# A change to a kernel

A Trainium2 kernel in raw Bass. Each change is traced through the code before it is run; then its result is given, and at the end why.

## The inputs

From the reference program:

~~~python
kernel_name = 'mk_gnn_resnorm_d2_gnn_r32_7be6f5'
~~~

The reference program's inputs, by name, type and shape:

~~~text
x: float32 [50000, 128]
src: int32 [50000]
dst: int32 [50000]
edge_attr_128: float32 [50000, 128]
L0_gnn_Wm1: float32 [256, 256]
L0_gnn_bm1: float32 [256]
L0_gnn_Wm2: float32 [256, 128]
L0_gnn_bm2: float32 [128]
L0_gnn_Wn: float32 [256, 128]
L0_gnn_bn: float32 [128]
L1_gnn_WQ: float32 [128, 128]
L1_gnn_WK: float32 [128, 128]
L1_gnn_WV: float32 [128, 128]
L1_gnn_WE: float32 [128, 128]
L1_gnn_gamma1: float32 [128]
L1_gnn_beta1: float32 [128]
L1_gnn_gamma2: float32 [128]
L1_gnn_beta2: float32 [128]
L1_gnn_W1: float32 [128, 256]
L1_gnn_b1: float32 [256]
L1_gnn_W2: float32 [256, 128]
L1_gnn_b2: float32 [128]
~~~

## The kernel

This version passes the check below. Parts that the changes do not touch are left out, as marked.

~~~python
from contextlib import ExitStack
import concourse.bass as bass
from concourse import mybir
F32 = mybir.dt.float32
I32 = mybir.dt.int32
ALU = mybir.AluOpType
ACT = mybir.ActivationFunctionType
AX = mybir.AxisListType
P = 128
D = 128
ROWS = 8
BLOCK = P * ROWS
HALF = BLOCK // 2
TILES = 4
GROUP = P * TILES
SPANS = (1, 2, 2, 3)
FIRST = (0, 1, 3, 5)
# ... lines 18 to 24 stand in the diff
DH = D // HEADS
AT = D + HEADS
LN_EPS = 1e-5
BN_EPS = 1e-5
ATTN_EPS = 1e-6
CLIP = 5.0
def rows_of(table, first, n=BLOCK, rows=ROWS):
    return table[bass.ds(first, n), :].rearrange("(p r) c -> p (r c)", r=rows)
def window_of(table, base, j):
    return table[bass.ds(base, SPANS[j] * P), :].rearrange("(p c) f -> p (c f)", c=SPANS[j])
def chunks_of(j):
    return slice(FIRST[j], FIRST[j] + SPANS[j])
def parts_of(n):
    whole = n - n % 16
    return [(a, b) for a, b in ((0, whole), (whole, n)) if b > a]
def loop(eng, first, end):
    if end > first:
        yield first
    if end > first + 1:
        with eng.Fori(first + 1, end) as i:
            yield i
def gate(g, eng):
    eng.sem_inc(g.gates[eng.engine], 1)
class Graph:
    def __init__(self, nc, ctx, args):
        self.nc = nc
        self.x = args["x"]
        self.src = args["src"]
        self.dst = args["dst"]
        self.edge_attr_128 = args["edge_attr_128"]
        self.L0_gnn_Wm1 = args["L0_gnn_Wm1"]
        self.L0_gnn_bm1 = args["L0_gnn_bm1"]
        self.L0_gnn_Wm2 = args["L0_gnn_Wm2"]
        self.L0_gnn_bm2 = args["L0_gnn_bm2"]
        self.L0_gnn_Wn = args["L0_gnn_Wn"]
        self.L0_gnn_bn = args["L0_gnn_bn"]
        self.L1_gnn_WQ = args["L1_gnn_WQ"]
        self.L1_gnn_WK = args["L1_gnn_WK"]
        self.L1_gnn_WV = args["L1_gnn_WV"]
        self.L1_gnn_WE = args["L1_gnn_WE"]
        self.L1_gnn_gamma1 = args["L1_gnn_gamma1"]
        self.L1_gnn_beta1 = args["L1_gnn_beta1"]
        self.L1_gnn_gamma2 = args["L1_gnn_gamma2"]
        self.L1_gnn_beta2 = args["L1_gnn_beta2"]
        self.L1_gnn_W1 = args["L1_gnn_W1"]
        self.L1_gnn_b1 = args["L1_gnn_b1"]
        self.L1_gnn_W2 = args["L1_gnn_W2"]
        self.L1_gnn_b2 = args["L1_gnn_b2"]
        self.out = args["out"]
        self.N = self.x.shape[0]
        self.E = self.src.shape[0]
        self.BLOCKS = -(-self.N // BLOCK)
        self.GROUPS = -(-self.E // GROUP)
        self.NP = self.BLOCKS * BLOCK
        self.EP = self.GROUPS * GROUP
        self.QUARTER = self.GROUPS * P
        self.TAIL_PARTS = (self.N - (self.BLOCKS - 1) * BLOCK) // ROWS
        self.RESIDENT = min(34, self.BLOCKS - 3)
        self.TAIL_EDGES = self.E - 3 * self.QUARTER - (self.GROUPS - 2) * P
        self.FILL_ROW = self.N
        self.SPARE_ROWS = self.NP
        assert self.N % ROWS == 0 and self.BLOCKS % 2 == 1 and self.BLOCKS > 2
        assert self.GROUPS == 2 * self.BLOCKS and 0 < self.TAIL_EDGES < P
        assert self.FILL_ROW < self.NP and self.N >= WINDOW
        def dram(name, shape, dt=F32):
            return nc.dram_tensor(name, shape, dt)
        self.gates = {eng.engine: ctx.enter_context(nc.semaphore(f"gate{n}"))
                      for n, eng in enumerate((nc.gpsimd, nc.sync, nc.vector))}
        self.sums = [dram(f"sums{t}", (self.NP + GROUP, D)) for t in range(2)]
        self.attn_sums = dram("attn_sums", (self.NP + GROUP, AT))
        self.x1_table = dram("x1_table", (self.NP, D))
        self.turned_table = dram("turned_table", (self.BLOCKS * P, BLOCK))
        self.offset_table = dram("offset_table", (self.EP,), I32)
        self.base_table = dram("base_table", (self.GROUPS * TILES,), I32)
        def sb(name, shape, dt=F32):
            return ctx.enter_context(nc.sbuf_tensor(name, shape, dt))
        self.ident = sb("ident", [P, P])
        self.Wm1_sb = sb("Wm1_sb", [P, 2, 2 * D])
        self.Wm2n_sb = sb("Wm2n_sb", [P, 2, D])
        self.Wna_sb = sb("Wna_sb", [P, D])
# ... lines 105 to 606 left out
def load_windows(g, s, sp, runs, i, b, table, windows):
    sp.wait_ge(s["target_rows_picked"][b], i + runs)
    gate(g, sp)
    for j in PICKED:
# ... lines 611 to 626 left out
def find_target_rows(g, s, dve, runs, i, b, offsets, target_row):
    dve.wait_ge(s["offsets_loaded"][b], (i + runs) * 16 + 16)
    dve.wait_ge(s["target_rows_picked"][b], i + runs)
    for streams in ALIKE:
        some = [j for j in streams if j in PICKED]
# ... lines 632 to 666 left out
def pass_messages(g, s, k, table, zeros=None):
    nc = g.nc
    PAIRS = g.GROUPS // 2
    runs = k * PAIRS
    with ExitStack() as ctx:
# ... lines 672 to 702 left out
        def _(pool):
# ... lines 704 to 713 left out
            in_its_form(
# ... lines 715 to 717 left out
                lambda eng: gather_and_add_windows(
                    g, s, eng, runs,
                    lambda b, j: [source(b, j), target(b, j)] if j in FETCHED else [source(b, j)],
# ... lines 721 to 742 left out
        def _(pe):
# ... lines 744 to 791 left out
            def pick_targets(i, b, tiles):
                if tiles[0] == 0:
                    pe.wait_ge(s["turn_copied"][1], (i + runs) * 2 + b)
                    pe.wait_ge(s["target_rows_found"][b], i + runs + 1)
                    pe.wait_ge(s["windows_loaded"][b], (i + runs + 1) * 16 * len(PICKED))
                for j in tiles:
                    to = ps_turn[1][:, j * P:(j + 1) * P]
                    if j in FETCHED:
                        mm = pe.transpose(to, gathered[b][1][:, j, :], g.ident[:, :])
                        continue
                    for c in range(SPANS[j]):
                        mm = pe.matmul(to, windows[b][:, FIRST[j] + c, :], target_row[b][:, FIRST[j] + c, :],
                                       start=(c == 0), stop=(c == SPANS[j] - 1))
                if tiles[-1] == TILES - 1:
                    mm.then_inc(s["target_rows_picked"][b], 1)
            def sum_windows(i, b):
                n = (i + runs) * 2 + b
                pe.wait_ge(s["messages_ready"], n + 1)
                pe.wait_ge(s["spread_ready"][b], i + runs + 1)
                pe.wait_ge(s["result_ready"][1 - b], i + runs + b)
                for j in halves[0] + halves[1]:
                    u, at = place_of(j)
                    for c in range(SPANS[j]):
                        mm = pe.matmul(ps_sum[u][:, (at + c) * D:(at + c + 1) * D], spread[b][:, FIRST[j] + c, :],
                                       messages[:, j, :], start=True, stop=True)
                mm.then_inc(s["combined"], 1)
            def windowed(pe):
                def step(i, b, last):
                    then = (i + b, 1 - b)
                    first_layer(i, b)
                    if not last:
                        turn_sources(*then)
                        pick_targets(*then, [0])
                    second_layer(i, b)
                    if not last:
                        pick_targets(*then, [1, 2, 3])
                    sum_windows(i, b)
                turn_sources(0, 0)
                pick_targets(0, 0, [0, 1, 2, 3])
                for i in loop(pe, 0, PAIRS - 1):
                    step(i, 0, False)
                    step(i, 1, False)
                step(PAIRS - 1, 0, False)
                step(PAIRS - 1, 1, True)
            in_its_form(g, pe, general, windowed)
        @block.scalar
        def _(act):
            def copy_sources(i, b):
                act.wait_ge(s["ends_turned"][0], (i + runs) * 2 + b + 1)
                act.activation(turned[0][:, :], ps_turn[0][:, :], ACT.Relu if k else ACT.Copy
                               ).then_inc(s["turn_copied"][0], 1)
            def next_numbers(i, b):
                act.copy(numbers[b][:, :], g.gather_rows[:, bass.ds(i * 2 + (b + 2), 1), :]
                         .rearrange("p a t -> p (a t)")).then_inc(s["numbers_ready"][b], 1)
            def first_hidden(i, b):
                act.wait_ge(s["hidden_summed"][0], (i + runs) * 2 + b + 1)
                act.activation(hidden[0][:, :], ps_hidden[0][:, :], ACT.Relu,
                               bias=g.bm1_col[:, 0:1]).then_inc(s["hidden_ready"][0], 1)
            def copy_result(i, b):
                wait_for_scatters(s, act, b, i + runs)
                if k == 0:
                    act.wait_ge(s["rows_found"], i * 2 + b + 1)
                act.copy(targets_to[b][:, :], g.scatter_rows[:, bass.ds(i * 2 + b, 1), :]
                         .rearrange("p a t -> p (a t)"))
                act.wait_ge(s["combined"], (i + runs) * 2 + b + 1)
                act.copy(result[b][:, :, :].rearrange("p j c -> p (j c)"),
                         ps_sum[0][:, :]).then_inc(s["result_ready"][b], 1)
            def copy_window_sums(i, b):
                wait_for_scatters(s, act, b, i + runs)
                act.wait_ge(s["combined"], (i + runs) * 2 + b + 1)
                for u in range(2):
                    last = act.copy(window_sums[b][:, 4 * u:4 * u + 4, :].rearrange("p c f -> p (c f)"),
                                    ps_sum[u][:, :])
                last.then_inc(s["result_ready"][b], 1)
            def general(act):
                for i in loop(act, 0, PAIRS):
                    for b in range(2):
                        copy_sources(i, b)
                        act.wait_ge(s["ends_turned"][1], (i + runs) * 2 + b + 1)
                        next_numbers(i, b)
# ... lines 872 to 885 stand in the diff
                step(PAIRS - 1, 0, False)
                step(PAIRS - 1, 1, True)
            for b in range(2):
                act.copy(numbers[b][:, :], g.gather_rows[:, b, :]).then_inc(s["numbers_ready"][b], 1)
            in_its_form(g, act, general, windowed)
        @block.vector
        def _(dve):
            def second_hidden(i, b):
                dve.wait_ge(s["hidden_summed"][1], (i + runs) * 2 + b + 1)
                dve.tensor_scalar(hidden[1][:, :], ps_hidden[1][:, :], g.bm1_col[:, 1:2], 0.0, ALU.add,
                                  ALU.max).then_inc(s["hidden_ready"][1], 1)
            def copy_targets():
                if k:
                    copy = dve.tensor_scalar(turned[1][:, :], ps_turn[1][:, :], 0.0, None, ALU.max)
                else:
                    copy = dve.tensor_copy(turned[1][:, :], ps_turn[1][:, :])
                copy.then_inc(s["turn_copied"][1], 1)
            def add_bias(i, b):
                dve.wait_ge(s["messages_summed"], (i + runs) * 2 + b + 1)
                dve.tensor_tensor(messages[:, :, :], ps_msg[:, :].rearrange("p (j c) -> p j c", c=D),
                                  g.bm2n_all[:, :].unsqueeze(1).broadcast_to([P, TILES, D]),
                                  ALU.add).then_inc(s["messages_ready"], 1)
            def find_rows(i, b):
                if k == 0:
                    find_scatter_rows(g, s, dve, i, b, same, matches, repeats, moved)
            def general(dve):
                for i in loop(dve, 0, PAIRS):
                    for b in range(2):
                        find_same(g, s, dve, runs, i, b, offsets, same)
                        find_rows(i, b)
                        dve.wait_ge(s["ends_turned"][1], (i + runs) * 2 + b + 1)
                        copy_targets()
                        second_hidden(i, b)
                        add_bias(i, b)
            def windowed(dve):
                def step(i, b, remain):
                    second_hidden(i, b)
                    add_bias(i, b)
                    if remain > 0:
                        dve.wait_ge(s["target_rows_picked"][1 - b], i + b + runs + 1)
                        copy_targets()
                        find_spread(g, s, dve, runs, i + b, 1 - b, spread,
                                    lambda: dve.wait_ge(s["combined"], (i + runs) * 2 + b))
                    if remain > 1:
                        find_target_rows(g, s, dve, runs, i + 1, b, offsets, target_row)
                find_target_rows(g, s, dve, runs, 0, 0, offsets, target_row)
                find_target_rows(g, s, dve, runs, 0, 1, offsets, target_row)
                find_spread(g, s, dve, runs, 0, 0, spread, lambda: dve.wait_ge(s["combined"], runs * 2))
                dve.wait_ge(s["target_rows_picked"][0], runs + 1)
                copy_targets()
                for i in loop(dve, 0, PAIRS - 1):
                    step(i, 0, 3)
                    step(i, 1, 2)
                step(PAIRS - 1, 0, 1)
                step(PAIRS - 1, 1, 0)
            in_its_form(g, dve, general, windowed)
def over_blocks(g, eng, body):
    for i in loop(eng, 0, g.BLOCKS // 2):
        body(i * 2, i, 0, False)
        body(i * 2 + 1, i, 1, False)
    body(g.BLOCKS - 1, g.BLOCKS // 2, 0, True)
def over_kept_blocks(g, eng, body):
    for first, end, kept in ((0, g.RESIDENT // 2, True), (g.RESIDENT // 2, g.BLOCKS // 2, False)):
        if end > first:
            for i in loop(eng, first, end):
                body(i * 2, i, 0, False, kept)
                body(i * 2 + 1, i, 1, False, kept)
    body(g.BLOCKS - 1, g.BLOCKS // 2, 0, True, False)
def block_of(g, kept, n, buffer):
    return g.kept[:, bass.ds(n, 1), :].rearrange("p a c -> p (a c)") if kept else buffer[:, :]
def row_statistics(g, dve, s, total, stats, moments, n):
    for r in range(ROWS):
        last = dve.bn_stats(stats[:, r, :], total[:, r * D:(r + 1) * D])
    last.then_inc(s["row_stats"], 1)
    dve.wait_ge(s["row_stats"], n + 1)
    gate(g, dve)
    for r in range(ROWS):
        last = dve.bn_aggr(moments[:, r, :], stats[:, r, :])
    last.then_inc(s["row_moments"], 1)
def finish_messages(g, s):
# ... lines 966 to 1032 left out
def ahead(i, b, by):
    return i + (b + by) // 2, (b + by) % 2
def attend(g, s):
    nc = g.nc
    PAIRS = g.GROUPS // 2
    with ExitStack() as ctx:
# ... lines 1039 to 1078 left out
        def _(pool):
# ... lines 1080 to 1088 left out
            in_its_form(
# ... lines 1090 to 1092 left out
                lambda eng: gather_and_add_windows(
                    g, s, eng, 0, lambda b, j: [end(b, j, e) for e in range(1 + (j in FETCHED))],
# ... lines 1095 to 1125 left out
        def _(pe):
# ... lines 1127 to 1141 left out
            def pick_targets(i, b):
                pe.wait_ge(s["targets_copied"], i * 2 + b)
                pe.wait_ge(s["target_rows_found"][b], i + 1)
                pe.wait_ge(s["windows_loaded"][b], (i + 1) * 16 * len(PICKED))
                for j in PICKED:
# ... lines 1147 to 1149 left out
                if not FETCHED:
                    mm.then_inc(s["target_rows_picked"][b], 1)
            def turn_fetched(i, b):
                for j in FETCHED:
                    mm = pe.transpose(ps_target[:, j * P:(j + 1) * P], gathered[b][1][:, j, :], g.ident[:, :])
                if FETCHED:
                    mm.then_inc(s["target_rows_picked"][b], 1)
# ... lines 1157 to 1194 left out
                        for c in range(SPANS[j]):
                            at = (place_of(j)[1] + c) * AT
                            mm = pe.matmul(ps_sum[r % 2][:, at:at + AT], spread[b][:, FIRST[j] + c, :],
                                           messages[b][:, j, :], start=True, stop=True)
                    mm.then_inc(s["combined"][b], 1)
            def general(pe):
                for i in loop(pe, 0, PAIRS):
                    for b in range(2):
                        turn_edges(i, b)
                        turn_sources(i, b, gathers=2 * TILES)
                        turn_targets(i, b)
                        project(i, b)
                        combine(i, b)
            def windowed(pe):
                def turn_group(i, b):
                    turn_edges(i, b)
                    pick_targets(i, b)
                    turn_sources(i, b)
                    turn_fetched(i, b)
                def step(i, b, remain):
                    if remain > 0:
                        project(*ahead(i, b, 1))
                    if remain > 1:
                        turn_group(*ahead(i, b, 2))
                    sum_windows(i, b)
                turn_group(0, 0)
                project(0, 0)
                turn_group(0, 1)
                for i in loop(pe, 0, PAIRS - 1):
                    step(i, 0, 3)
                    step(i, 1, 2)
                step(PAIRS - 1, 0, 1)
                step(PAIRS - 1, 1, 0)
            in_its_form(g, pe, general, windowed)
        @block.scalar
        def _(act):
            def copy_edges(i, b):
                act.wait_ge(s["edges_turned"][b], i + 1)
                act.copy(edges_t[:, :], ps_turn[:, :]).then_inc(s["edges_copied"], 1)
            def copy_sources(i, b):
                act.wait_ge(s["sources_turned"], i * 2 + b + 1)
                act.copy(sources_t[:, :], ps_turn[:, :]).then_inc(s["sources_copied"], 1)
            def next_numbers(i, b):
                act.copy(numbers[b][:, :], g.gather_rows[:, bass.ds(i * 2 + (b + 2), 1), :]
                         .rearrange("p a t -> p (a t)")).then_inc(s["numbers_ready"][b], 1)
            def copy_keys_values(i, b):
                act.wait_ge(s["kv_projected"], i * 2 + b + 1)
                act.wait_ge(s["values_weighted"], i * 2)
                act.copy(keys_values[b][:, :, :].rearrange("p j c -> p (j c)"), ps_kv[:, :]
                         ).then_inc(s["kv_copied"], 1)
            def weigh(i, b, parts):
                act.wait_ge(s["clipped"], i * 2 + b + 1)
                act.wait_ge(s["combined"][b], i * parts)
                act.activation(messages[b][:, :, D:AT], clipped[:, :].rearrange("p (j h) -> p j h", h=HEADS),
                               ACT.Exp).then_inc(s["weights_ready"], 1)
            def copy_window_sums(i, b):
                wait_for_scatters(s, act, b, i)
                for r in range(3):
                    act.wait_ge(s["combined"][b], 3 * i + r + 1)
                    cols = sum(SPANS[j] for j in rounds[r])
                    copied = s["part_copied"] if r < 2 else s["result_ready"][b]
                    act.copy(window_sums[b][:, round_at[r]:round_at[r] + cols, :].rearrange("p c f -> p (c f)"),
                             ps_sum[r % 2][:, 0:cols * AT]).then_inc(copied, 1)
            def copy_result(i, b):
                wait_for_scatters(s, act, b, i)
                act.copy(targets_to[b][:, :], g.scatter_rows[:, bass.ds(i * 2 + b, 1), :]
                         .rearrange("p a t -> p (a t)"))
                act.wait_ge(s["combined"][b], i + 1)
                for u in range(2):
                    last = act.copy(result[b][:, 2 * u:2 * u + 2, :].rearrange("p j c -> p (j c)"),
                                    ps_sum[u][:, 0:2 * AT])
                last.then_inc(s["result_ready"][b], 1)
            def general(act):
                for i in loop(act, 0, PAIRS):
                    for b in range(2):
                        copy_edges(i, b)
                        copy_sources(i, b)
                        act.wait_ge(s["targets_turned"], i * 2 + b + 1)
                        next_numbers(i, b)
                        copy_keys_values(i, b)
# ... lines 1275 to 1280 stand in the diff
                    if remain > 1:
                        copy_edges(*ahead(i, b, 2))
                    if remain > 0:
# ... lines 1284 to 1299 stand in the diff
                    step(i, 0, 3)
                    step(i, 1, 2)
                step(PAIRS - 1, 0, 1)
                step(PAIRS - 1, 1, 0)
            for b in range(2):
                act.copy(numbers[b][:, :], g.gather_rows[:, b, :]).then_inc(s["numbers_ready"][b], 1)
            in_its_form(g, act, general, windowed)
        @block.vector
        def _(dve):
            def copy_targets():
                dve.tensor_copy(targets_t[:, :], ps_target[:, :]).then_inc(s["targets_copied"], 1)
            def score_edges(i, b):
                n = i * 2 + b
                dve.wait_ge(s["queries_projected"], n + 1)
                dve.wait_ge(s["kv_copied"], n + 1)
                dve.wait_ge(s["edges_used"], n)
                dve.tensor_tensor(qk[:, :, :], ps_query[:, :].rearrange("p (j c) -> p j c", c=D),
                                  keys_values[b][:, :, 0:D], ALU.mult).then_inc(s["multiplied"], 1)
                dve.wait_ge(s["multiplied"], n + 1)
                dve.wait_ge(s["edges_projected"], n + 1)
                dve.wait_ge(s["scored"], n)
                dve.tensor_tensor(qke[:, :, :], qk[:, :, :], ps_edge[:, :].rearrange("p (j c) -> p j c", c=D),
                                  ALU.mult).then_inc(s["edges_used"], 1)
                dve.wait_ge(s["edges_used"], n + 1)
                dve.wait_ge(s["scaled"], n)
                dve.tensor_reduce(score[:, :], qke[:, :, :].rearrange("p j (h c) -> p (j h) c", h=HEADS),
                                  AX.X, ALU.add).then_inc(s["scored"], 1)
                dve.wait_ge(s["scored"], n + 1)
                dve.wait_ge(s["clipped"], n)
                dve.tensor_scalar(low[:, :], score[:, :], DH ** -0.5, CLIP, ALU.mult,
                                  ALU.min).then_inc(s["scaled"], 1)
                dve.wait_ge(s["scaled"], n + 1)
                dve.wait_ge(s["weights_ready"], n)
                dve.tensor_scalar(clipped[:, :], low[:, :], -CLIP, None, ALU.max).then_inc(s["clipped"], 1)
            def weigh_values(i, b):
                n = i * 2 + b
                dve.wait_ge(s["weights_ready"], n + 1)
                dve.tensor_tensor(
                    messages[b][:, :, 0:D].rearrange("p j (h c) -> p j h c", h=HEADS),
                    keys_values[b][:, :, D:2 * D].rearrange("p j (h c) -> p j h c", h=HEADS),
                    messages[b][:, :, D:AT].unsqueeze(3).broadcast_to([P, TILES, HEADS, DH]),
                    ALU.mult).then_inc(s["values_weighted"], 1)
            def general(dve):
                for i in loop(dve, 0, PAIRS):
                    for b in range(2):
                        find_same(g, s, dve, 0, i, b, offsets, same)
                        dve.wait_ge(s["targets_turned"], i * 2 + b + 1)
                        copy_targets()
                        score_edges(i, b)
                        weigh_values(i, b)
            def windowed(dve):
                def spread_targets(i, b):
                    find_spread(g, s, dve, 0, i, b, spread, lambda: dve.wait_ge(s["combined"][b], 3 * i))
                def copy_picked(i, b):
                    dve.wait_ge(s["target_rows_picked"][b], i + 1)
                    copy_targets()
                def step(i, b, remain):
                    if remain > 0:
                        spread_targets(*ahead(i, b, 1))
                        score_edges(*ahead(i, b, 1))
                        weigh_values(*ahead(i, b, 1))
                    if remain > 1:
                        copy_picked(*ahead(i, b, 2))
                    if remain > 2:
                        find_target_rows(g, s, dve, 0, *ahead(i, b, 3), offsets, target_row)
                find_target_rows(g, s, dve, 0, 0, 0, offsets, target_row)
                spread_targets(0, 0)
                find_target_rows(g, s, dve, 0, 0, 1, offsets, target_row)
                copy_picked(0, 0)
                score_edges(0, 0)
                weigh_values(0, 0)
                copy_picked(0, 1)
                find_target_rows(g, s, dve, 0, 1, 0, offsets, target_row)
                for i in loop(dve, 0, PAIRS - 2):
                    step(i, 0, 5)
                    step(i, 1, 4)
                step(PAIRS - 2, 0, 3)
                step(PAIRS - 2, 1, 2)
                step(PAIRS - 1, 0, 1)
                step(PAIRS - 1, 1, 0)
# ... lines 1380 to 1695 left out
def gnn_then_transformer(nc, **args):
    with ExitStack() as ctx:
# ... lines 1698 to 1715 left out
        messages = sems("m", "gathered numbers_ready result_ready same_ready offsets_loaded turn_copied "
                             "ends_turned hidden_ready hidden_summed windows_loaded target_rows_found "
                             "target_rows_picked spread_ready",
# ... lines 1719 to 1743 left out
        attend(g, sems("t", "gathered numbers_ready result_ready same_ready offsets_loaded edges_loaded "
                            "windows_loaded target_rows_found target_rows_picked edges_turned "
# ... lines 1746 to 1776 left out
~~~

## The check

Each version is built for the chip and then run in the instruction-level simulator with its race detector on. The run must end, and the outputs must be finite and agree with the reference within bounds. A version can fail by a data race, a semaphore race, a deadlock, NaN or inf, wrong values, a read of memory that it has not written, or a refusal by the build. The simulator fills memory that was never written with NaN and refuses most reads of bytes that still belong to an earlier tile. The race detector takes semaphore waits and drains, with what follows from them, as order. Queue order serves between TensorE's matmuls and transposes, except in the row-tile case below; on another engine it does not order a compute instruction's write after an earlier compute instruction's read, whatever the distance. It also counts as data races, when nothing orders them, two engines on one PSUM bank and 32-partition quadrant, reads included; two matmuls from different row tiles of one tiling mode into one bank and quadrant; and two Pool instructions in which different Q7 cores both read or both write the same 16 partitions, the cores being counted from each operand's start partition. A wait on an engine's compute instruction covers its earlier compute instructions. Most reads of SBUF or PSUM bytes last written under another tensor's name are refused, padding included.

## Change 1, to the kernel above

~~~diff
--- before.py
+++ after.py
@@ -18,7 +18,7 @@
 ALIKE = ((0,), (1, 2), (3,))
 CHUNKS = sum(SPANS)
 WINDOW = P * max(SPANS)
-PICKED = (0, 1, 2, 3)
+PICKED = (0, 1, 2)
 FETCHED = tuple(j for j in range(TILES) if j not in PICKED)
 GATHERS = TILES + len(FETCHED)
 HEADS = 8
@@ -872,14 +872,18 @@
                         first_hidden(i, b)
                         copy_result(i, b)
             def windowed(act):
+                def after_picks(i, b):
+                    if FETCHED:
+                        act.wait_ge(s["target_rows_picked"][b], i + runs + 1)
+                    next_numbers(i, b)
                 def step(i, b, last):
                     first_hidden(i, b)
                     if not last:
                         copy_sources(i + b, 1 - b)
-                        next_numbers(i + b, 1 - b)
+                        after_picks(i + b, 1 - b)
                     copy_window_sums(i, b)
                 copy_sources(0, 0)
-                next_numbers(0, 0)
+                after_picks(0, 0)
                 for i in loop(act, 0, PAIRS - 1):
                     step(i, 0, False)
                     step(i, 1, False)
@@ -1275,6 +1279,10 @@
                         weigh(i, b, 1)
                         copy_result(i, b)
             def windowed(act):
+                def after_picks(i, b):
+                    if FETCHED:
+                        act.wait_ge(s["target_rows_picked"][b], i + 1)
+                    next_numbers(i, b)
                 def step(i, b, remain):
                     if remain > 0:
                         copy_keys_values(*ahead(i, b, 1))
@@ -1284,16 +1292,16 @@
                         weigh(*ahead(i, b, 1), 3)
                     if remain > 1:
                         copy_sources(*ahead(i, b, 2))
-                        next_numbers(*ahead(i, b, 2))
+                        after_picks(*ahead(i, b, 2))
                     copy_window_sums(i, b)
                 copy_edges(0, 0)
                 copy_sources(0, 0)
-                next_numbers(0, 0)
+                after_picks(0, 0)
                 copy_keys_values(0, 0)
                 copy_edges(0, 1)
                 weigh(0, 0, 3)
                 copy_sources(0, 1)
-                next_numbers(0, 1)
+                after_picks(0, 1)
                 for i in loop(act, 0, PAIRS - 1):
                     act.wait_ge(s["table_loaded"], i)
                     act.activation(unused[:, :], g.eps_col[:, :], ACT.Exp).then_inc(s["table_loaded"], 1)
~~~

### Trace

1. The diff, in order.
- Hunk 1: `PICKED` becomes (0,1,2). So `FETCHED` = (3,) and `GATHERS` = 5. This touches the window loads, `target_row`, `gathered[b][1][:, 3, :]`, columns 384..511 of `ps_turn[1]` and `ps_target`, and the counts of `gathered`, `windows_loaded` and `target_rows_picked`.
- Hunk 2: in `pass_messages`, Scalar calls `after_picks`, which waits `target_rows_picked[b] >= i + runs + 1` before `next_numbers`.
- Hunk 3: `attend` gets the same helper, with threshold `i + 1`.
- Hunk 4: its three call sites in `attend`: the step and the prologue for (0,0) and (0,1).

2. Is the data for tile 3 now right? Before, three chunks (FIRST 5, SPANS 3) were multiplied by one-hot rows into columns 384..511. Now `pe.transpose(to, gathered[b][1][:, j, :], g.ident[:, :])` puts the transposed target rows in the same columns. Both forms give features on partitions and edges on columns. For k=1 `copy_targets` applies max with 0 afterwards to all columns, so gathered rows get the same relu as picked ones. Layout and values correspond.

3. Are the PE operands legal? The transpose reads two SBUF operands of 128 by 128 fp32 and writes 512 bytes per partition at byte 1536 of a 2 KiB bank. That ends exactly at 2048. Tiles 0..2 are finished groups by then, so clearing the bank's bits loses no partial sum; the Trainium skill's PSUM page says that only bits are cleared, not data.

4. Do window counts match? `load_windows` runs `for j in PICKED`, and PE waits `(i + runs + 1) * 16 * len(PICKED)`. With three loads: 48 for i=0, 96 for i=1, 48*PAIRS at the end of pass 0, and 48*(PAIRS+1) first in pass 1 with runs = PAIRS. Producer and consumer use the same tuple. The increment itself stands in lines left out.

5. `find_target_rows` meets `streams` = (3,) and builds `some` = []. Could that break the build or lose the increment of `target_rows_found`? The deciding lines 632 to 666 are left out. The filter `some = [j for j in streams if j in PICKED]` exists for partial tuples, but no printed line settles the empty case, so it stays a residual doubt.

6. Who orders the gather before the new transpose? In `pass_messages`, `turn_sources(*then)` precedes `pick_targets(*then, [0])` on PE; at the start `turn_sources(0, 0)` precedes `pick_targets(0, 0, [0, 1, 2, 3])`. In `attend`, `turn_fetched` follows `turn_sources`. The `gathered` wait is in lines left out; the general call `turn_sources(i, b, gathers=2 * TILES)` shows that the count is a parameter, with 8 gathers there. The windowed form needs 5: 80 for the first trip, 160 for the second. Pool passes a list with both ends for `j in FETCHED`, so 2 for tile 3 and 1 for each other tile, total 5, equal to `GATHERS`.

7. Can the next gather overwrite `gathered[b][1]` before PE reads it? Pool's gathers for (i+1, b) need the fresh `numbers[b]`. For (0,0) in pass 0, PE transposes tile 3 and raises `target_rows_picked[0]` to 1; Scalar waits for 1 and only then writes `numbers[0]` with index 2 and increments `numbers_ready[0]`. Middle trip: `after_picks(i + b, 1 - b)` in step (5,1) is (6,0), threshold 7, which is the increment of `pick_targets(6,0)`. In pass 1, runs shifts both sides by PAIRS. The last call is (PAIRS-1, 1), from step (PAIRS-1, 0). The write after read is closed by that wait, given Pool's wait on `numbers_ready`, whose line is left out.

8. Without hunk 2 only `ends_turned[0]` would order it, and that can fire before tiles [1,2,3] are picked. Hunk 2 covers precisely that gap. The increment sits on the last transpose; matmuls complete in program order, so it covers the earlier reads of windows and `target_row` too.

9. Does the new Scalar wait close a cycle in `pass_messages`? At step (i,b) Scalar has issued `first_hidden(i,b)` and `copy_sources(then)`. PE then needs `second_layer(i,b)`, whose inputs are those two hidden halves (Scalar's done, Vector's `second_hidden` first in its step), and `pick_targets(then)`: `turn_copied[1]`, found rows and windows, all from work of earlier steps. `copy_window_sums(i,b)` already waited for `combined`, which PE raises after the same picks. Only `next_numbers` moves later, and it feeds the gathers after `then`. No cycle. Prologue: PE picks (0,0) right after turning its sources; Vector has issued both `find_target_rows` calls without needing Scalar's later work.

10. Does it close a cycle in `attend`? The increment moves from `pick_targets` to `turn_fetched`, because `if not FETCHED` is now false; exactly one increment per group remains. PE for (0,0): edges, picks, sources (Scalar's `copy_edges(0,0)` comes first), fetched, count 1. Scalar then has `copy_sources(0,0)` and `after_picks(0,0)`, satisfied without `copy_keys_values`.

11. For (0,1): PE needs `targets_copied >= 1`. Vector's `copy_picked(0,0)` waits `target_rows_picked[0] >= 1`, already reached. `project(0,0)` gets its sources and targets copies. Scalar reaches `weigh(0,0,3)` once Vector clips, then `copy_sources(0,1)` and its wait on `[1] >= 1`; PE's `turn_fetched(0,1)` has no further need of Scalar. Closed.

12. Middle and last trips of `attend`: step (i,0) treats ahead 2 = (i+1,0), threshold i+2, raised in `turn_group(i+1,0)`. PE runs that before `sum_windows(i,0)`, and Scalar runs the wait before `copy_window_sums(i,0)`. PE needs `targets_copied >= 2i+2`, made by Vector's `copy_picked(i,1)` in the step before. At step (PAIRS-2,1) ahead 2 is (PAIRS-1,1); later steps have remain at most 1 and call nothing.

13. Is `ps_target` safe when the last part is written later? `pick_targets` waits `targets_copied >= n`, so the previous copy is over; `copy_picked` waits for the increment on `turn_fetched`. Vector never reads a half-written bank.

14. Semaphore race? `target_rows_picked[b]` is raised by PE alone, in order, and Scalar is one more waiter. The next `gathered[b]` increments cannot start before PE has passed its wait, since `numbers_ready` follows PE's increment. No wait can be met by a foreign increment.

15. Fill edges: E = 3*QUARTER + (GROUPS-2)*P + TAIL_EDGES, so all padding lies in stream 3, the fetched one. Its source gather already meets padding in every group of the tail; the target numbers' fill is set in lines left out. `FILL_ROW < NP` keeps row N inside an NP-row table; whether each table's fill row is written is not printed.

16. Weighing. No printed line yields a race or cycle. The riskiest new access is the gather into `gathered[b][1][:, 3, :]` against PE's transpose, closed by `act.wait_ge(s["target_rows_picked"][b], i + runs + 1)` and its twin. What remains is the empty stream in step 5 and the padding in step 15. The forecast is a pass.

Verdict before the run: it passes the check (chance of passing: 80 in 100).

### Result

The version passed the check. It also gave the right result on a Trainium2 chip.

## Why change 1 passed

A near version failed with a data race:

~~~text
RaceCondition: Single-core race (core 0)
WRITE(gathered01_m0) without proper synchronization with prior op READ(gathered01_m0) which is PE instruction #813, but this WRITE is only synchronized with PE instructions through #807. The current op is SDMA packets on SWDGE queue 0 (qPoolDynamic) engines 0,1,2,3,4,5,6,7,8,9,10,11,12,13,14,15 (#63 on engine 0).
[cut]
~~~

From that version to this one:

~~~diff
--- before.py
+++ after.py
@@ -873,12 +873,16 @@
                         copy_result(i, b)
             def windowed(act):
+                def after_picks(i, b):
+                    if FETCHED:
+                        act.wait_ge(s["target_rows_picked"][b], i + runs + 1)
+                    next_numbers(i, b)
                 def step(i, b, last):
                     first_hidden(i, b)
                     if not last:
                         copy_sources(i + b, 1 - b)
-                        next_numbers(i + b, 1 - b)
+                        after_picks(i + b, 1 - b)
                     copy_window_sums(i, b)
                 copy_sources(0, 0)
-                next_numbers(0, 0)
+                after_picks(0, 0)
                 for i in loop(act, 0, PAIRS - 1):
                     step(i, 0, False)
@@ -1276,4 +1280,8 @@
                         copy_result(i, b)
             def windowed(act):
+                def after_picks(i, b):
+                    if FETCHED:
+                        act.wait_ge(s["target_rows_picked"][b], i + 1)
+                    next_numbers(i, b)
                 def step(i, b, remain):
                     if remain > 0:
@@ -1285,14 +1293,14 @@
                     if remain > 1:
                         copy_sources(*ahead(i, b, 2))
-                        next_numbers(*ahead(i, b, 2))
+                        after_picks(*ahead(i, b, 2))
                     copy_window_sums(i, b)
                 copy_edges(0, 0)
                 copy_sources(0, 0)
-                next_numbers(0, 0)
+                after_picks(0, 0)
                 copy_keys_values(0, 0)
                 copy_edges(0, 1)
                 weigh(0, 0, 3)
                 copy_sources(0, 1)
-                next_numbers(0, 1)
+                after_picks(0, 1)
                 for i in loop(act, 0, PAIRS - 1):
                     act.wait_ge(s["table_loaded"], i)
~~~

With `PICKED = (0, 1, 2)`, tile 3 is gathered, and PE reads it last: `pe.transpose(to, gathered[b][1][:, j, :], g.ident[:, :])` follows all window matmuls. The weak place is reuse of that buffer. Scalar's `next_numbers` releases the following gathers into buffer `b`. In the near version it followed only `copy_sources`, whose wait is `ends_turned[0]`, an event of the source transposes.

The message fits. The DMA write to `gathered01_m0` (likely `gathered[0][1]` of the first message pass) is ordered only through PE #807, while the read is #813. In the prologue, `pick_targets(0, 0, [0, 1, 2, 3])` issues 1 + 2 + 2 = 5 window matmuls and then the transpose. So #807 is likely the last source transpose and #813 the tile 3 transpose, six later.

`act.wait_ge(s["target_rows_picked"][b], i + runs + 1)` closes this: the semaphore is raised by the last transpose, and the numbers are written after it. The rule, from the message, is that a write needs synchronization with the earlier read itself, not with an earlier PE instruction. In `attend`, `turn_fetched` raises the semaphore and the twin wait uses `i + 1`. That pass without its wait was not run to a message.

The trace in hindsight. The forecast was right. Steps 7 and 8 decided it: they name the overwrite of `gathered[b][1]`, the too-early `ends_turned[0]`, and the wait that covers the transpose, which is what the near version's race shows. Steps 9 to 12 rightly find no cycle; the thresholds 7, i+2 and 2i+2 recount correctly.

Steps 4 to 7 and 15 leaned partly on left-out lines: the window increment, the empty list in `find_target_rows`, the `gathered` wait, Pool's `numbers_ready` wait and the fill rows. The pass settles that the empty stream (3,) builds and that these caused no failure under the check's inputs; the reported correct chip result agrees.

To carry over. When a tile moves from one source to a gathered buffer that another engine reads later, check that the signal which releases the next gather follows that last read, and not only an earlier read of its sibling buffer on the same engine.
